# A change to a kernel

A Trainium2 kernel in raw Bass. Each change is traced through the code before it is run; then its result is given, and at the end why.

## The kernel

This version passes the check below. Parts that the changes do not touch are left out, as marked.

~~~python
import concourse.bass as bass
from concourse import mybir
from contextlib import ExitStack
def moe_program(nc, x, cond, q_right, gate, W_in, b_in, W_gate, b_gate, W1, b1, W2, b2, W_out, b_out, out):
    f32, f16, bf16, i32 = mybir.dt.float32, mybir.dt.float16, mybir.dt.bfloat16, mybir.dt.int32
    ALU, ACT, AX = mybir.AluOpType, mybir.ActivationFunctionType, mybir.AxisListType
    P = 128
    N, D = x.shape
    E, _, F = W1.shape
    KD, KF = D // P, F // P
    NT = N // P
    K = 2
    TS = 256
    H = TS // P
    NTILE = (K * N + E * (TS - 1)) // TS
    NA = NTILE * H
    CH = D // 4
    NCOND = cond.shape[0]
    XG = 4
    NG = NT // XG
    NP = NT // 2
    LG = 2
    LQ4 = 4
    LT = NT // LG
    zbuf = nc.dram_tensor("z_by_token", (N, 2 * D), f16, kind="Internal").ap()
    ybuf = nc.dram_tensor("y_by_choice", (K * N + NTILE * TS, D), f32, kind="Internal").ap()
    ctx = ExitStack()
    with ctx:
        def sb(name, shape, dt):
            return ctx.enter_context(nc.sbuf_tensor(name, shape, dt))
        def sem(name):
            return ctx.enter_context(nc.semaphore(name))
        bank = [ctx.enter_context(nc.psum_tensor(f"bank{i}", [P, 512], f32)) for i in range(8)]
        FB = [bank[i] for i in (0, 1, 6, 7)]
        XB = [bank[i] for i in (2, 3)]
        YB = [bank[i] for i in (4, 5)]
        LB = [bank[i] for i in (6, 7)]
        TB = [bank[i] for i in (2, 3)]
        ZB = [bank[i] for i in (0, 1, 4, 5)]
        w1s = sb("w1s", [P, E, 2, KD, F], f16)
        w2s = sb("w2s", [P, E, 2, KF, D], f16)
        ident = sb("ident", [P, P], f32)
        ident16 = sb("ident16", [P, P], f16)
        ones = sb("ones", [P, P], f32)
        ones16 = sb("ones16", [P, P], f16)
        ones3 = sb("ones3", [3, P], bf16)
        before = sb("before", [P, P], f16)
        mask = sb("mask", [P, CH], f32)
        iota_row = sb("iota_row", [P, P], f32)
        iota_e = sb("iota_e", [P, E], f32)
        t16 = sb("t16", [P, NT], f16)
        iota16 = sb("iota16", [P, P, 2], f16)
        widx = sb("widx", [P, K, 2], f32)
        dhalf = sb("dhalf", [P, 2 * K, NA], f32)
        dsum = sb("dsum", [P, NA], f32)
        pad_row = sb("pad_row", [P, NA], f32)
        scan_keep = sb("scan_keep", [P, E, NT], f32)
        qsrc = sb("qsrc", [P, 4 + NCOND + 1], f32)
        wgr = sb("wgr", [P, KD, E], f32)
        brow = sb("brow", [E * KF + KD, P], f32)
        bgr = sb("bgr", [1, E], f32)
        b2b = sb("b2b", [P, E, D], f32)
        boutb = sb("boutb", [P, D], f32)
        wout = sb("wout", [P, KD, D], f32)
        lq = sb("lq", [P, 4, 4], f32)
        rq = sb("rq", [P, 4, 4], f32)
        coef = sb("coef", [P, 4, 4], f32)
        ctmp = sb("ctmp", [P, 4, 4], f32)
        nrm = sb("nrm", [P, 8, 2], f32)
        qsq = sb("qsq", [P, 16], f32)
        wg = sb("wg", [P, KD, P // LQ4], f32)
        bT = sb("bT", [P, E * KF + KD], f32)
        bg = sb("bg", [P, E], f32)
        front1 = w1s[:, 1:E].bitcast(f32).rearrange("p e l k f -> p (e l k f)")
        front2 = w2s[:, 1:E].bitcast(f32).rearrange("p e l k f -> p (e l k f)")
        def cut1(at, n, pattern, **sizes):
            return front1[:, at:at + n].rearrange(pattern, **sizes)
        def cut2(at, n, pattern, **sizes):
            return front2[:, at:at + n].rearrange(pattern, **sizes)
# ... lines 80 to 91 left out
        TE = NT * E
# ... lines 93 to 98 left out
        mx = sb("mx", [P, 6, NT], f32)
        route = sb("route", [P, K, NT], f32)
        cnt = sb("cnt", [P, 8, E], f32)
        cnti = sb("cnti", [P, 2, E], i32)
# ... lines 103 to 112 left out
        src = sb("src", [P, 2, NA], i32)
        tile_e = sb("tile_e", [1, NTILE], i32)
        te = front2[0:1, 8192:8192 + 2 * NTILE * E].rearrange("p (s a e) -> p s a e", s=2, a=NTILE)
        zss = sb("zss", [P, NT // 2], f32)
        xmax = sb("xmax", [P, NG + 2], f32)
# ... lines 118 to 137 left out
        kk = sb("kk", [P, 6, E], f32)
        cbits = sb("cbits", [P, 3, 2, E], i32)
        b1p = sb("b1p", [P, E, KF], f32)
        b1sq = sb("b1sq", [P, E, KF], f32)
        zj = sb("zj", [P, 2 * D], bf16)
        RAW = KD * F
        region = sb("region", [P, (3 * KF + 2 * KD) * TS + 4 * H * D + 2 * RAW], f32)
        midf = region[:, 0:KF * TS].rearrange("p (b c) -> p b c", b=4)
        xs = region[:, KF * TS:(KF + 2 * KD) * TS].bitcast(f16).rearrange("p (s l k t) -> p s l k t", s=2, l=2, k=KD)
        xsr = region[:, KF * TS:(KF + 2 * KD) * TS].bitcast(f16).rearrange("p (s m t) -> p s m t", s=2, m=2 * KD)
        mids = region[:, (KF + 2 * KD) * TS:(3 * KF + 2 * KD) * TS].bitcast(f16).rearrange(
            "p (s l b c) -> p s l b c", s=2, l=2, b=4)
        RG = (3 * KF + 2 * KD) * TS
        gx = region[:, RG:RG + 2 * H * D].bitcast(f16).rearrange("p (s h d) -> p s h d", s=2, h=H)
        ysb = region[:, RG + 2 * H * D:RG + 4 * H * D].rearrange("p (s h d) -> p s h d", s=2, h=H)
        RR = RG + 4 * H * D
        raw1 = region[:, RR:RR + RAW].rearrange("p (k f) -> p k f", k=KD)
# ... lines 155 to 157 left out
        CT = 2
        NS = NT // CT
        SF = CT * K * D
        fin1 = w1s[:, 1:E].bitcast(f32).rearrange("p e l k f -> p (e l k f)")
        fin2 = w2s[:, 1:E].bitcast(f32).rearrange("p e l k f -> p (e l k f)")
        NF1 = (E - 1) * KD * F // SF
        def pairs(i):
            at = fin1[:, i * SF:(i + 1) * SF] if i < NF1 else fin2[:, (i - NF1) * SF:(i - NF1 + 1) * SF]
            return at.rearrange("p (t k d) -> p t k d", t=CT, k=K)
        ztok, y1r = (fin2[:, (NS - NF1 + i) * SF:(NS - NF1 + i + 1) * SF].rearrange(
            "p (s t d) -> p s t d", s=2, t=CT) for i in range(2))
        zt = fin2[:, (NS - NF1 + 2) * SF:(NS - NF1 + 3) * SF].rearrange("p (s t k c) -> p s t k c", s=2, t=CT, k=KD)
        XC = NT // 4
# ... lines 171 to 173 left out
        def residual(i):
            c, q = divmod(i, XC // CT)
            return xres[c][:, q * CT * D:(q + 1) * CT * D].rearrange("p (t d) -> p t d", t=CT)
# ... lines 177 to 230 left out
        s_mh, s_mq = sem("mid_high"), sem("mid_split")
        s_yp, s_ys = sem("y_product"), sem("y_ready")
        s_sc = [sem(f"rows_scattered{i}") for i in range(2)]
        s_yi = [sem(f"pairs_loaded{i}") for i in range(NS)]
        s_y1 = sem("first_choice_scaled")
        s_z = sem("choices_mixed")
# ... lines 237 to 248 left out
        def quarter(j, i):
            if i < 2:
                return raw1[:, i, :], w1s[:, j, 0, i, :], w1s[:, j, 1, i, :], s12[:, j, 0:1].bitcast(f32)
            k = slice((i - 2) * KF // 2, (i - 1) * KF // 2)
            return tuple(a.rearrange("p k d -> p (k d)") for a in (raw2[:, k], w2s[:, j, 0, k], w2s[:, j, 1, k])
                         ) + (s12[:, j, 1:2].bitcast(f32),)
        def later(i, n):
            return not isinstance(i, int) or i >= n
        GT = NT * P * K // TS // E
        def tiles(eng, step):
            for a in range(GT):
                step(a, a % 2, 0, a)
            with eng.Fori(1, E - 1) as g:
                for t in range(GT):
                    step(g * GT + t, t % 2, g, t)
            for a in range((E - 1) * GT, NTILE):
                step(a, a % 2, a // GT, a % GT)
        def combine(step):
            for i in range(NS):
                step(i, i % 2)
        XB0 = 30
        @block.sync
        def _(sp):
# ... lines 272 to 280 left out
            sp.dma_start(wgr[:], W_gate.rearrange("(k p) n -> p k n", p=P)).then_inc(s_small, 16)
            sp.dma_start(brow[0:E * KF, :], b1.rearrange("e (c p) -> (e c) p", p=P)).then_inc(s_small, 16)
            sp.dma_start(brow[E * KF:E * KF + KD, :], b_in.rearrange("(k p) -> k p", p=P)).then_inc(s_small, 16)
            sp.dma_start(bgr[:], b_gate.rearrange("(a e) -> a e", a=1)).then_inc(s_small, 16)
            for g in range(1, NG):
# ... lines 286 to 288 left out
            def load_w1(j):
                e = sp.value_load(order_i[0:1, j:j + 1], min_val=0, max_val=E - 1)
                if j:
                    sp.wait_ge(s_wl, 4 * j - 2)
                sp.dma_start(raw1[:], W1[bass.ds(e, 1)].rearrange("e (k p) f -> p (e k) f", p=P)).then_inc(s_w1, 16)
            def load_w2(j):
                e = sp.value_load(order_i[0:1, j:j + 1], min_val=0, max_val=E - 1)
                if j:
                    sp.wait_ge(s_wl, 4 * j)
                sp.dma_start(raw2[:], W2[bass.ds(e, 1)].rearrange("e (k p) f -> p (e k) f", p=P)).then_inc(s_w2, 16)
                sp.dma_start(b2b[:, j, :], b2[bass.ds(e, 1), :].rearrange("e d -> (e d)").partition_broadcast(P)
                             ).then_inc(s_w2, 16)
            def turn(a):
                sp.wait_ge(s_g[a % 2], 16 * H * ((a + 1) // 2))
                if a >= 2:
                    sp.wait_ge(s_mp, 4 * (a - 1))
                for h in range(H):
                    sp.dma_start(xsr[:, a % 2, :, h * P:(h + 1) * P], gx[:, a % 2, h, :], transpose=True
                                 ).then_inc(s_xd[a % 2], 16)
            def load_residual():
                sp.wait_ge(s_wl, 4 * E)
                sp.wait_ge(s_yp, N // TS + 1)
                for c in range(4):
                    sp.dma_start(xres[c].rearrange("p (t d) -> p t d", t=XC), x_t[:, c * XC:(c + 1) * XC, :]
                                 ).then_inc(s_xf[c], 16)
            def store_z(i):
                sp.wait_ge(s_zlo, i + 1)
                sp.dma_start(z_t[:, 2 * i:2 * i + 2, :], zst[:, i % 4].rearrange("p t l d -> p t (l d)")
                             ).then_inc(s_zst[i % 4], 16)
# ... lines 318 to 327 left out
            load_w2(1)
            for a in range(NTILE):
                if a + 2 < NTILE:
                    turn(a + 2)
                j = a // GT + 2
                if a % GT == 1 and j < E:
                    load_w1(j)
                if a % GT == 2 and j < E:
                    load_w2(j)
                if a == XB0 - 3:
                    load_residual()
            sp.wait_ge(s_sc[0], 16 * H * ((NTILE + 1) // 2))
            sp.wait_ge(s_sc[1], 16 * H * (NTILE // 2))
            for i in range(NS):
                sp.dma_start(pairs(i), y_t[:, i * CT:(i + 1) * CT]).then_inc(s_yi[i], 16)
            sp.wait_ge(s_st, 16 * NS)
        @block.gpsimd
        def _(pool):
            chain = [0]
            def link(ins):
                chain[0] += 1
                ins.then_inc(s_pc, 1)
                pool.wait_ge(s_pc, chain[0])
            g = nc.gpsimd
            link(g.memset(ident[:], 0.0))
# ... lines 353 to 366 left out
            g.memset(wg[:], 0.0)
            g.iota(iota_row[:], [[1, P]], base=0, channel_multiplier=0, allow_small_or_imprecise_dtypes=True)
            g.iota(iota_e[:], [[1, E]], base=-E, channel_multiplier=0, allow_small_or_imprecise_dtypes=True)
            g.iota(t16[:], [[0, 2], [P, NT // 2]], base=1, channel_multiplier=1, allow_small_or_imprecise_dtypes=True)
            g.iota(iota16[:], [[1, P], [0, 2]], base=0, channel_multiplier=0, allow_small_or_imprecise_dtypes=True)
            g.iota(widx[:], [[1, K], [K * N // 2, 2]], base=0, channel_multiplier=0,
                   allow_small_or_imprecise_dtypes=True)
            g.iota(pad_row[:], [[P, NA]], base=K * N + 2, channel_multiplier=1,
                   allow_small_or_imprecise_dtypes=True)
            link(g.memset(scan_keep[:], 1.0))
            g.memset(scan_keep[:, :, 0:1], 0.0).then_inc(s_const, 1)
            def table(j):
                e = pool.value_load(order_i[0:1, j:j + 1], min_val=0, max_val=E - 1)
                pool.wait_ge(s_s, j + 1)
                hx = hf[:, 0:1]
                u, low, k2, k3, k4, k5 = (kk[:, i, j:j + 1] for i in range(6))
                link(g.tensor_copy(h12[:, j, :], hw[:, j, :]))
                link(g.tensor_scalar(u, h12[:, j, 0:1], hx, None, ALU.add))
                link(g.tensor_scalar(low, u, hbr[:, 1, j:j + 1], 0.0, ALU.subtract, ALU.max))
                link(g.tensor_scalar(k2, low, hbr[:, 2, j:j + 1], -1.0, ALU.subtract, ALU.mult))
                link(g.tensor_scalar(k3, h12[:, j, 0:1], k2, hzf[:, 1:2], ALU.add, ALU.add))
                link(g.tensor_scalar(k4, h12[:, j, 1:2], k2, 127.0 - 77.0, ALU.subtract, ALU.add))
                link(g.tensor_scalar(k5, k2, 127.0, None, ALU.add))
                link(g.tensor_scalar(cbits[:, :, 0, j:j + 1], kk[:, 3:6, j:j + 1], 1.0, 254.0, ALU.max, ALU.min))
                link(g.tensor_scalar(cbits[:, :, 1, j:j + 1], cbits[:, :, 0, j:j + 1], float(1 << 23), None,
                                     ALU.mult))
                g.tensor_tensor(b1p[:, j, :], bT[:, 0:E * KF].rearrange("p (e c) -> p e c", e=E)[
                    :, bass.ds(e, 1), :].rearrange("p e c -> p (e c)"),
                    cbits[:, 2, 1, j:j + 1].bitcast(f32).to_broadcast([P, KF]), ALU.mult).then_inc(s_tab, 1)
            def gather(a):
                for h in range(H):
                    at = src[:, 1, a * H + h:a * H + h + 1]
                    g.indirect_dma_start(out=gx[:, a % 2, h, :], out_offset=None, in_=zbuf,
                                         in_offset=bass.IndirectOffsetOnAxis(ap=at, axis=0)
                                         ).then_inc(s_g[a % 2] if a else s_f[h], 16)
            def scatter(a):
                pool.wait_ge(s_ys, a + 1)
                for h in range(H):
                    at = dst[:, a * H + h:a * H + h + 1]
                    g.indirect_dma_start(out=ybuf, out_offset=bass.IndirectOffsetOnAxis(ap=at, axis=0),
                                         in_=ysb[:, a % 2, h, :], in_offset=None).then_inc(s_sc[a % 2], 16)
            pool.wait_ge(s_idx, 1)
            for q in range(4):
                pool.wait_ge(s_zst[q], 16 * (NT // 8))
            gather(0)
            gather(1)
            pool.wait_ge(s_ho, 1)
            table(0)
            for a in range(NTILE):
                if a + 2 < NTILE:
                    if a == 0:
                        pool.wait_ge(s_r0p, 1)
                    else:
                        pool.wait_ge(s_xd[a % 2], 16 * H * ((a + 1) // 2))
                    gather(a + 2)
                if a % GT == 2 and a // GT + 1 < E:
                    table(a // GT + 1)
                if a:
                    scatter(a - 1)
            scatter(NTILE - 1)
            for i in range(NS):
                pool.wait_ge(s_o, i + 1)
                pool.dma_start(out_t[:, i * CT:(i + 1) * CT, :], residual(i)).then_inc(s_st, 16)
        @block.scalar
        def _(act):
            s = nc.scalar
            act.wait_ge(s_n2, 1)
            s.activation(nrm[:, 1, :], nrm[:, 0, :], ACT.Sqrt).then_inc(s_root, 1)
            def copy_xt(i):
                act.wait_ge(s_xtp, i + 1)
                s.activation(xt_sb[:, i].rearrange("p t k c -> p (t k c)"), TB[i % 2][:], ACT.Copy
                             ).then_inc(s_xt, 1)
            def exp(g):
                act.wait_ge(s_ml, g + 1)
                t = slice(g * LT, (g + 1) * LT)
                s.activation(ex[:, t], dl[:, t], ACT.Exp).then_inc(s_exp, 1)
            def z_out(i):
                act.wait_ge(s_zpr, i + 1)
                if i >= 4:
                    act.wait_ge(s_zst[i % 4], 16 * (i // 4))
                s.activation(zst[:, i % 4, :, 0, :], ZB[i % 4][:].rearrange("p (t d) -> p t d", t=2), ACT.Copy,
                             scale=sx[:, 0:1].bitcast(f32)).then_inc(s_zc, 1)
            def z_squares(i):
                act.wait_ge(s_zc, i + 1)
                if i:
                    act.wait_ge(s_zsq, i)
                s.activation(zj[:].rearrange("p (t d) -> p t d", t=2), zst[:, i % 4, :, 0, :], ACT.Square,
                             accum_out=zss[:, i:i + 1]).then_inc(s_zsq, 1)
            def w1_squares(j):
                act.wait_ge(s_w1, 16 * (j + 1))
                s.activation(w1s[:, j, 0].rearrange("p k f -> p (k f)"), raw1.rearrange("p k f -> p (k f)"),
                             ACT.Square, accum_out=wss[:, 0:1]).then_inc(s_sq1, 1)
            def w2_squares(j):
                act.wait_ge(s_w2, 32 * (j + 1))
                s.activation(w2s[:, j, 0].rearrange("p k f -> p (k f)"), raw2.rearrange("p k f -> p (k f)"),
                             ACT.Square, accum_out=wss[:, 1:2]).then_inc(s_sq2, 1)
            def piece(j, i):
                act.wait_ge(s_s, j + 1)
                raw, high, _, scale = quarter(j, i)
                s.activation(high, raw, ACT.Copy, scale=scale).then_inc(s_wh, 1)
            def copy_logits(g):
                act.wait_ge(s_lgp, g + 1)
                s.activation(lgt[:, g], LB[g][:], ACT.Copy).then_inc(s_lgc, 1)
            for i in range(NP // 2):
                copy_xt(i)
            copy_logits(0)
            for i in range(NP // 2, NP):
                copy_xt(i)
                if i == 9:
                    act.wait_ge(s_we, 1)
                    s.activation(zj[:], weff.rearrange("p k d -> p (k d)"), ACT.Square,
                                 accum_out=bss[:, E + 1:E + 2]).then_inc(s_wsq, 1)
            exp(0)
            copy_logits(1)
            act.wait_ge(s_sx, 1)
            act.wait_ge(s_wsq, 1)
            z_out(0)
            exp(1)
# ... lines 485 to 492 left out
            for i in range(4):
                piece(0, i)
            act.wait_ge(s_te, 1)
            act.wait_ge(s_ho, 1)
            act.wait_ge(s_r0p, 1)
            s.activation(xsr[:, 0, 0:KD].rearrange("p m t -> p (m t)"), XB[0][:].bitcast(f16)[:, 0:KD * TS], ACT.Copy
                         ).then_inc(s_r0h, 1)
            def tile(a, par, j):
                r = act.value_load(tile_e[0:1, a:a + 1], min_val=0, max_val=E - 1)
                if a % GT == 0 and j < E:
                    act.wait_ge(s_tab, j + 1)
                for b in range(4):
                    act.wait_ge(s_mp, a * 4 + (b + 1))
                    if a:
                        act.wait_ge(s_mq, a * 4 + (b - 3))
                    for c in range(2):
                        f = 2 * b + c
                        m = s.activation(midf[:, b, c * TS:(c + 1) * TS], FB[b][:, c * TS:(c + 1) * TS], ACT.Relu,
                                         bias=b1p[:, bass.ds(r, 1), f:f + 1].rearrange("p e c -> p (e c)"),
                                         scale=cbits[:, 0, 1, bass.ds(r, 1)].bitcast(f32))
                    m.then_inc(s_mf, 1)
                if j + 1 < E:
                    if a % GT == 0:
                        w1_squares(j + 1)
                        w2_squares(j + 1)
                    if 0 < a % GT < 3:
                        for i in range(2):
                            piece(j + 1, 2 * (a % GT - 1) + i)
            for a in range(NTILE):
                tile(a, a % 2, a // GT)
            def copy_mix(i, par):
                act.wait_ge(s_zp, i + 1)
                if i >= 2:
                    act.wait_ge(s_op, i - 1)
                s.activation(zt[:, par].rearrange("p t k c -> p (t k c)"), bank[par][:], ACT.Copy).then_inc(s_zt, 1)
            def scale_first(i, par):
                act.wait_ge(s_yi[i], 16)
                if i >= 2:
                    act.wait_ge(s_z, i - 1)
                for t in range(CT):
                    m = s.activation(y1r[:, par, t, :], pairs(i)[:, t, 0, :], ACT.Copy,
                                     scale=route[:, 0, i * CT + t:i * CT + t + 1])
                m.then_inc(s_y1, 1)
                if i >= 1:
                    copy_mix(i - 1, 1 - par)
            combine(scale_first)
            copy_mix(NS - 1, (NS - 1) % 2)
        @block.vector
        def _(dve):
            v = nc.vector
            chain = [0]
            def link(ins):
                chain[0] += 1
                ins.then_inc(s_dc, 1)
                dve.wait_ge(s_dc, chain[0])
            def bc(ap, shape):
                return ap.to_broadcast(shape)
            dve.wait_ge(s_q, 16 * 6)
            link(v.tensor_tensor(qsq[:, 0:4 + NCOND], qsrc[:, 0:4 + NCOND], qsrc[:, 0:4 + NCOND], ALU.mult))
            v.tensor_reduce(nrm[:, 2, 0:1], qsq[:, 0:4], AX.X, ALU.add)
            link(v.tensor_reduce(nrm[:, 2, 1:2], qsq[:, 4:4 + NCOND], AX.X, ALU.add))
            v.tensor_scalar(nrm[:, 0, :], nrm[:, 2, :], 1e-8, None, ALU.add).then_inc(s_n2, 1)
            LQ = [[0, -1, -2, -3], [1, 0, -3, 2], [2, 3, 0, -1], [3, -2, 1, 0]]
            RQ = [[0, 1, 2, 3], [-1, 0, -3, 2], [-2, 3, 0, -1], [-3, -2, 1, 0]]
            for table, first, signs in ((lq, 4, LQ), (rq, 0, RQ)):
                for i in range(4):
                    for j in range(4):
                        q = signs[i][j]
                        last = v.tensor_scalar(table[:, i, j:j + 1], qsrc[:, first + abs(q):first + abs(q) + 1],
                                               -1.0 if q < 0 else 1.0, None, ALU.mult)
            last.then_inc(s_lr, 1)
            dve.wait_ge(s_lr, 1)
            for m in range(4):
# ... lines 566 to 587 left out
            dve.wait_ge(s_btp, 1)
            v.tensor_copy(bT[:], bank[7][:, 0:E * KF + KD]).then_inc(s_bt, 1)
            dve.wait_ge(s_bt, 1)
            v.tensor_copy(binrep[:], bc(bT[:, E * KF:E * KF + KD].unsqueeze(2), [P, KD, P])).then_inc(s_rep, 1)
            dve.wait_ge(s_win, 16 * 2)
            for q in range(3):
# ... lines 594 to 601 left out
            def powers(j, at):
                dve.wait_ge(s_sp, j + 1)
                link(v.tensor_copy(wn[:, j], at))
                link(v.tensor_scalar(hw[:, j], wn[:, j].bitcast(i32), 24, None, ALU.logical_shift_right))
                link(v.tensor_scalar(hk[:, j], hw[:, j], -1.0, 204.0, ALU.mult, ALU.add))
                v.tensor_scalar(s12[:, j], hk[:, j], 23, None, ALU.logical_shift_left).then_inc(s_s, 1)
                dve.wait_ge(s_s, j + 1)
            def piece(j, i):
                raw, high, low, scale = quarter(j, i)
                dve.wait_ge(s_wh, 4 * j + i + 1)
                v.scalar_tensor_tensor(low, raw, scale, high, ALU.mult, ALU.subtract).then_inc(s_wl, 1)
            link(v.tensor_tensor(b1sq[:].rearrange("p e c -> p (e c)"), bT[:, 0:E * KF], bT[:, 0:E * KF], ALU.mult))
            link(v.tensor_tensor(binsq[:], bT[:, E * KF:E * KF + KD], bT[:, E * KF:E * KF + KD], ALU.mult))
            v.tensor_reduce(bss[:, E:E + 1], binsq[:], AX.X, ALU.add)
            v.tensor_reduce(bss[:, 0:E], b1sq[:], AX.X, ALU.add).then_inc(s_bsq, 1)
            def x_max(g):
                dve.wait_ge(s_x[g], 16)
                v.tensor_reduce(xmax[:, g:g + 1], xin[:, g * XG:(g + 1) * XG].rearrange("p t d -> p (t d)"), AX.X,
                                ALU.max, apply_absolute_value=True).then_inc(s_xmx, 1)
            for g in range(2):
                x_max(g)
# ... lines 623 to 633 left out
            def x_top():
                dve.wait_ge(s_xm1, 1)
                v.tensor_reduce(xtop[:], bank[5][0:1, 0:P], AX.X, ALU.max).then_inc(s_xm2, 1)
            def z_scale():
                dve.wait_ge(s_xm3, 1)
                v.tensor_copy(sqo[:, 1:1 + E], bank[5][:, 256:256 + E])
                link(v.tensor_scalar(zbd[:, 0:1], bank[5][:, 192:193], 2.0 * D, None, ALU.mult))
                link(v.tensor_tensor(zbd[:, 1:2], zbd[:, 0:1], bank[5][:, 257 + E:258 + E], ALU.mult))
                link(v.scalar_tensor_tensor(zbd[:, 2:3], bank[5][:, 256 + E:257 + E], 2.0, zbd[:, 1:2], ALU.mult,
                                            ALU.add))
                link(v.tensor_scalar(hz[:], zbd[:, 2:3].bitcast(i32), 24, None, ALU.logical_shift_right))
                link(v.tensor_scalar(sx[:, 1:2], hz[:], -1.0, 204.0, ALU.mult, ALU.add))
                v.tensor_scalar(sx[:, 0:1], sx[:, 1:2], 23, None, ALU.logical_shift_left).then_inc(s_sx, 1)
                dve.wait_ge(s_sx, 1)
            def exponents():
                v.tensor_scalar(ho[:, 1:1 + E], sqo[:, 1:1 + E].bitcast(i32), 24, None, ALU.logical_shift_right)
                link(v.tensor_copy(hzf[:, 0:1], hz[:]))
                v.tensor_copy(hf[:, 1:1 + E], ho[:, 1:1 + E])
                v.tensor_scalar(hzf[:, 1:2], hzf[:, 0:1], 127.0 - 154.0, None, ALU.add)
                link(v.tensor_scalar(hzf[:, 2:3], hzf[:, 0:1], -77.0, None, ALU.add))
            def z_low(i):
                dve.wait_ge(s_zc, i + 1)
                for t in range(2):
                    last = v.scalar_tensor_tensor(zst[:, i % 4, t, 1, :], ZB[i % 4][:, t * D:(t + 1) * D],
                                                  sx[:, 0:1].bitcast(f32), zst[:, i % 4, t, 0, :], ALU.mult,
                                                  ALU.subtract)
                last.then_inc(s_zlo, 1)
# ... lines 661 to 665 left out
                def wide(i):
                    return bc(mx[:, i, t].unsqueeze(2), T3)
# ... lines 668 to 708 left out
            link(v.tensor_scalar(cnti[:, 0, :], incl[:, :, NT - 1], float(TS - 1), None, ALU.add))
            link(v.tensor_scalar(cnti[:, 1, :], cnti[:, 0, :], TS.bit_length() - 1, None, ALU.logical_shift_right))
            link(v.tensor_copy(cnt[:, 3, :], cnti[:, 1, :]))
            link(v.tensor_tensor(etmp[:], pre[:], bc(cnt[:, 3, :].unsqueeze(1), E8), ALU.mult))
            link(v.tensor_reduce(cnt[:, 4, :], etmp[:], AX.X, ALU.add))
            link(v.tensor_scalar(cnt[:, 5, :], cnt[:, 4, :], float(TS), None, ALU.mult))
            link(v.tensor_tensor(sv[:], sv[:], bc(cnt[:, 5, :].unsqueeze(2), [P, E, NT]), ALU.add))
            link(v.tensor_tensor(ohs[:], oh[:], bc(sv[:].rearrange("p e t -> p t e").unsqueeze(1), [P, K, NT, E]),
# ... lines 717 to 724 left out
            NB = NT // 2
# ... lines 726 to 738 left out
            link(v.tensor_tensor(cnt[:, 6, :], cnt[:, 4, :], cnt[:, 3, :], ALU.add))
            link(v.tensor_tensor(te[:, 0], bc(iota_row[0:1, 0:NTILE].unsqueeze(2), [1, NTILE, E]),
                                 bc(cnt[0:1, 6, :].unsqueeze(1), [1, NTILE, E]), ALU.is_ge))
            link(v.tensor_reduce(te[:, 1, :, 0], te[:, 0], AX.X, ALU.add))
            v.tensor_scalar(tile_e[:], te[:, 1, :, 0], float(E - 1), None, ALU.min).then_inc(s_te, 1)
            exponents()
            link(v.tensor_tensor(etmp[:], pick[:], bc(hf[:, 1:1 + E].unsqueeze(1), E8), ALU.mult))
# ... lines 746 to 777 left out
            link(v.tensor_scalar(mx[:, 3, :], mx[:, 2, :], 1.0, None, ALU.add))
            link(v.reciprocal(route[:, 0, :], mx[:, 3, :]))
            v.tensor_tensor(route[:, 1, :], route[:, 0, :], mx[:, 2, :], ALU.mult)
            def y_out(a, par):
                r = dve.value_load(tile_e[0:1, a:a + 1], min_val=0, max_val=E - 1)
                dve.wait_ge(s_yp, a + 1)
                if a >= 2:
                    dve.wait_ge(s_sc[par], a // 2 * (16 * H))
                for h in range(H):
                    last = v.scalar_tensor_tensor(ysb[:, par, h, :], YB[par][:, h * D:(h + 1) * D],
                                                  cbits[:, 1, 1, bass.ds(r, 1)].bitcast(f32),
                                                  b2b[:, bass.ds(r, 1), :].rearrange("p e d -> p (e d)"),
                                                  ALU.mult, ALU.add)
                last.then_inc(s_ys, 1)
            def tile(a, par, j):
                for b in range(4):
                    dve.wait_ge(s_mf, a * 4 + (b + 1))
                    v.tensor_copy(mids[:, par, 0, b, :], midf[:, b, :]).then_inc(s_mh, 1)
                    dve.wait_ge(s_mh, a * 4 + (b + 1))
                    v.tensor_tensor(mids[:, par, 1, b, :], midf[:, b, :], mids[:, par, 0, b, :],
                                    ALU.subtract).then_inc(s_mq, 1)
                    if b == 2 and a % GT == 1 and j + 1 < E:
                        powers(j + 1, XB[0][:, 0:2])
                if 0 < a % GT < 3 and j + 1 < E:
                    for i in range(2):
                        piece(j + 1, 2 * (a % GT - 1) + i)
                if a:
                    y_out(a - 1, 1 - par)
            def add_bias(i):
                c, q = divmod(i, NS // 4)
                if q == 0:
                    dve.wait_ge(s_xf[c], 16)
                v.tensor_tensor(residual(i), residual(i), bc(boutb[:].unsqueeze(1), [P, CT, D]), ALU.add
                                ).then_inc(s_xb, 1)
            dve.wait_ge(s_te, 1)
            dve.wait_ge(s_r0p, 1)
            v.tensor_copy(xsr[:, 0, KD:2 * KD].rearrange("p m t -> p (m t)"), XB[1][:].bitcast(f16)[:, 0:KD * TS]
                          ).then_inc(s_r0l, 1)
            dve.wait_ge(s_tab, 1)
            dve.wait_ge(s_late, 16 * 2)
            for a in range(NTILE):
                tile(a, a % 2, a // GT)
                for i in range(2 * (a - XB0), 2 * (a - XB0) + 2):
                    if 0 <= i < NS:
                        add_bias(i)
            y_out(NTILE - 1, 0)
            def finish(i, par):
                dve.wait_ge(s_op, i + 1)
                dve.wait_ge(s_xb, i + 1)
                v.tensor_tensor(residual(i), bank[2 + par][:].rearrange("p (t d) -> p t d", t=CT), residual(i),
                                ALU.add).then_inc(s_o, 1)
            def mix(i, par):
                dve.wait_ge(s_y1, i + 1)
                if i >= 2:
                    dve.wait_ge(s_zp, i - 1)
                for t in range(CT):
                    last = v.scalar_tensor_tensor(ztok[:, par, t, :], pairs(i)[:, t, 1, :],
                                                  route[:, 1, i * CT + t:i * CT + t + 1], y1r[:, par, t, :],
                                                  ALU.mult, ALU.add)
                last.then_inc(s_z, 1)
                if i >= 2:
                    finish(i - 2, par)
            combine(mix)
            finish(NS - 2, 0)
            finish(NS - 1, 1)
        @block.tensor
        def _(pe):
            mm, tr = nc.tensor.matmul, nc.tensor.transpose
            NR = E * KF + KD
            pe.wait_ge(s_const, 1)
            pe.wait_ge(s_small, 16 * 4)
            tr(bank[7][:, 0:NR], brow[:], ident[0:NR, 0:NR]).then_inc(s_btp, 1)
            def x_pair(i):
                g = 2 * i // XG
                pe.wait_ge(s_x[g], 16)
                if i >= 2:
                    pe.wait_ge(s_xt, i - 1)
                for t in range(2):
                    for k in range(KD):
                        last = tr(TB[i % 2][:, (t * KD + k) * P:(t * KD + k + 1) * P],
                                  xin[:, 2 * i + t, k * P:(k + 1) * P], ident[:])
                last.then_inc(s_xtp, 1)
            def logits_half(g):
                pe.wait_ge(s_xt, (g + 1) * NP // 2)
                for k in range(KD):
                    for q in range(LQ4):
                        t = g * LT + q * (LT // LQ4)
                        last = mm(LB[g][q * (P // LQ4):(q + 1) * (P // LQ4), :], wg[:, k, :],
                                  xt_t[:, t:t + LT // LQ4, k, :], start=(k == 0), stop=(k == KD - 1))
                last.then_inc(s_lgp, 1)
            def logits_t(g):
                pe.wait_ge(s_lgc, g + 1)
                for b in range(LT // LQ4):
                    last = tr(LB[g][:, b * P:(b + 1) * P], lgt[:, g, b * P:(b + 1) * P], ident[:])
                last.then_inc(s_lgt, 1)
            def z_pair(i):
                if i >= 4:
                    pe.wait_ge(s_zlo, i - 3)
                if i == 3:
                    pe.wait_ge(s_sx, 1)
                mm(ZB[i % 4][:], ones3[:], bin3[:], start=True, stop=False, skip_group_check=True)
                for t in range(2):
                    for k in range(KD):
                        last = mm(ZB[i % 4][:, t * D:(t + 1) * D], xt_sb[:, i, t, k, :], weff[:, k, :],
                                  start=False, stop=(k == KD - 1), skip_group_check=True)
                last.then_inc(s_zpr, 1)
            def rows_of_slots(k):
                pe.wait_ge(s_ohu, k + 1)
                pe.wait_ge(s_oh, k + 1)
                for t in range(NT):
                    half, i = divmod(t, NT // 2)
                    m = 2 * k + half
                    last = mm(bank[7][:, m * NA:(m + 1) * NA], ohb[:, k, t // 2, :, t % 2],
                              oha[:, k, t // 2, :, t % 2], start=(i == 0), stop=(i == NT // 2 - 1))
                last.then_inc(s_ohp, 1)
# ... lines 893 to 896 left out
            for ki in range(KD):
                for kj in range(KD):
                    mm(bank[1][:, ki * D:(ki + 1) * D], rt[:, kj, ki * P:(ki + 1) * P], winr[:, kj, :],
                       start=(kj == 0), stop=(kj == KD - 1))
            for kd in range(KD):
                for kj in range(KD):
                    last = mm(bank[6][:, kd * D:(kd + 1) * D], winr[:, kj, kd * P:(kd + 1) * P], rt[:, kj, :],
                              start=(kj == 0), stop=(kj == KD - 1))
            last.then_inc(s_wep, 1)
# ... lines 906 to 908 left out
            for ki in range(KD):
                for kd in range(KD):
                    mm(bank[7][:, 128 + ki * E:128 + (ki + 1) * E], wefft[:, kd, ki * P:(ki + 1) * P], wgr[:, kd, :],
                       start=(kd == 0), stop=(kd == KD - 1))
            pe.wait_ge(s_rep, 1)
            for kd in range(KD):
                mm(bank[7][:, 192:192 + E], binrep[:, kd, :], wgr[:, kd, :], start=(kd == 0), stop=False)
            mm(bank[7][:, 192:192 + E], ones[0:1, :], bgr[:], start=False, stop=True).then_inc(s_wgp, 1)
            for i in range(6, 8):
                x_pair(i)
            def norms(j, at):
                pe.wait_ge(s_sq1, j + 1)
                pe.wait_ge(s_sq2, j + 1)
                mm(at, ones[:], wss[:], start=True, stop=True).then_inc(s_sp, 1)
            pe.wait_ge(s_wg, 1)
            pe.wait_ge(s_b3, 1)
# ... lines 925 to 935 left out
            pe.wait_ge(s_wsq, 1)
            mm(bank[5][:, 256:256 + E + 2], ones[:], bss[:], start=True, stop=True)
            mm(bank[5][:, 192:193], ones[0:1, :], xtop[:], start=True, stop=True).then_inc(s_xm3, 1)
            z_pair(0)
            logits_t(1)
            for i in range(1, NP):
                z_pair(i)
                if i == 2:
                    pe.wait_ge(s_m, LG)
                    m_et = m16[:].rearrange("p e t -> p (e t)")
                    mm(TB[0][:, 0:E * NT], before[:], m_et, start=True, stop=True)
                    mm(TB[0][:, E * NT:2 * E * NT], ones16[:], m_et, start=True, stop=True).then_inc(s_rank, 1)
                if i == 11:
                    rows_of_slots(0)
                if i == 12:
                    norms(0, TB[1][:, 0:2])
                if i == 13:
                    rows_of_slots(1)
            pe.wait_ge(s_zn, 1)
            tr(LB[0][0:1, 0:P], zmax[:, 0:1], ident[:]).then_inc(s_zt1, 1)
            pe.wait_ge(s_zt2, 1)
            mm(LB[0][:, 0:1], ones[0:1, :], ztop[:], start=True, stop=True).then_inc(s_zm, 1)
            def w1_at(e, l, k, c):
                return w1s[:, bass.ds(e, 1), l, k, c * P:(c + 1) * P].rearrange("p e f -> p (e f)")
            def w2_at(e, l, c):
                return w2s[:, bass.ds(e, 1), l, c, :].rearrange("p e f -> p (e f)")
            def first_layer(a, par, e, count, rank=None):
                if isinstance(a, int) and a == 0:
                    pe.wait_ge(s_r0h, 1)
                    pe.wait_ge(s_r0l, 1)
                else:
                    pe.wait_ge(s_xd[par], count * (16 * H))
                for b in range(4):
                    if later(a, 1):
                        pe.wait_ge(s_mf, a * 4 + (b - 3))
                    for c in range(2):
                        o = FB[b][:, c * TS:(c + 1) * TS]
                        for k in range(KD):
                            w = w1_at(e, 0, k, 2 * b + c)
                            mm(o, w, xs[:, par, 0, k, :], start=(k == 0), stop=False)
                            mm(o, w, xs[:, par, 1, k, :], start=False, stop=False)
                            last = mm(o, w1_at(e, 1, k, 2 * b + c), xs[:, par, 0, k, :], start=False,
                                      stop=(k == KD - 1))
                    last.then_inc(s_mp, 1)
                    if b == 1 and rank is not None:
                        norms(rank, XB[0][:, 0:2])
            def second_layer(a, par, e):
                if later(a, 2):
                    pe.wait_ge(s_ys, a - 1)
                for b in range(4):
                    pe.wait_ge(s_mq, a * 4 + (b + 1))
                    for c in range(2):
                        f = 2 * b + c
                        for l, w in ((0, 0), (1, 0), (0, 1)):
                            for h in range(H):
                                last = mm(YB[par][:, h * D:(h + 1) * D],
                                          mids[:, par, l, b, c * TS + h * P:c * TS + (h + 1) * P], w2_at(e, w, f),
                                          start=(f == 0 and l == 0 and w == 0 and h == 0),
                                          stop=(f == KF - 1 and w == 1), skip_group_check=True)
                last.then_inc(s_yp, 1)
            def expert(a):
                return pe.value_load(tile_e[0:1, bass.ds(a, 1)], min_val=0, max_val=E - 1)
            def tile(a, par, g, t):
                e = expert(a)
                if t == 0 and (not isinstance(a, int) or g < E):
                    pe.wait_ge(s_wl, g * 4 + 4)
                split = not isinstance(a, int) or g + 1 < E
                first_layer(a, par, e, g * (GT // 2) + (t + 1) // 2, g + 1 if t == 1 and split else None)
                if later(a, 1):
                    last = expert(a - 1)
                    if t == 2 and split:
                        pe.wait_ge(s_s, g + 2)
                    second_layer(a - 1, 1 - par, last)
            pe.wait_ge(s_ho, 1)
            for h in range(H):
                pe.wait_ge(s_f[h], 16)
                for m in range(2 * KD):
                    at = m % KD * TS + h * P
                    last = tr(XB[m // KD][:].bitcast(f16)[:, at:at + P], gx[:, 0, h, m * P:(m + 1) * P], ident16[:])
            last.then_inc(s_r0p, 1)
            pe.wait_ge(s_te, 1)
            tiles(pe, tile)
            second_layer(NTILE - 1, 0, expert(NTILE - 1))
            def project(i, par):
                pe.wait_ge(s_zt, i + 1)
                if i >= 2:
                    pe.wait_ge(s_o, i - 1)
                for t in range(CT):
                    for k in range(KD):
                        last = mm(bank[2 + par][:, t * D:(t + 1) * D], zt[:, par, t, k, :], wout[:, k, :],
                                  start=(k == 0), stop=(k == KD - 1))
                last.then_inc(s_op, 1)
            def mix_t(i, par):
                pe.wait_ge(s_z, i + 1)
                if i >= 2:
                    pe.wait_ge(s_zt, i - 1)
                for t in range(CT):
                    for k in range(KD):
                        last = tr(bank[par][:, (t * KD + k) * P:(t * KD + k + 1) * P],
                                  ztok[:, par, t, k * P:(k + 1) * P], ident[:])
                last.then_inc(s_zp, 1)
                if i >= 1:
                    project(i - 1, 1 - par)
            combine(mix_t)
            project(NS - 1, (NS - 1) % 2)
_ARGS = ['x', 'cond_256', 'L0_cond_q_right', 'L0_cond_spectral_gate', 'L0_ffn_W_in', 'L0_ffn_b_in', 'L0_ffn_W_gate',
         'L0_ffn_b_gate', 'L0_ffn_W1', 'L0_ffn_b1', 'L0_ffn_W2', 'L0_ffn_b2', 'L0_ffn_W_out', 'L0_ffn_b_out']
def kernel(**inputs):
    import numpy as _np
    import concourse.bacc as _bacc
    from concourse import mybir as _mybir
    from concourse.bass_utils import run_bass_kernel_spmd as _run
    nc = _bacc.Bacc("TRN2", target_bir_lowering=False, num_devices=1)
    arrays, args = {}, []
    for name in _ARGS:
        a = _np.ascontiguousarray(inputs[name])
        if name == 'x':
            a = a.reshape(-1, a.shape[-1])
        if name == 'L0_cond_spectral_gate':
            a = a.reshape(1, -1)
        arrays[f"in_{name}"] = a
        args.append(nc.dram_tensor(f"in_{name}", a.shape, _mybir.dt.from_np(a.dtype), kind="ExternalInput").ap())
    shape = _np.shape(inputs['x'])
    out = nc.dram_tensor("out_0", (shape[0] * shape[1], shape[2]), _mybir.dt.float32, kind="ExternalOutput").ap()
    moe_program(nc, *args, out)
    r = _run(nc, [arrays], core_ids=[0])
    return r.results[0]["out_0"].reshape(shape)
~~~

## The check

Each version is built for the chip and then run in the instruction-level simulator with its race detector on. The run must end, and the outputs must be finite and agree with the reference within bounds. A version can fail by a data race, a semaphore race, a deadlock, NaN or inf, wrong values, a read of memory that it has not written, or a refusal by the build. The simulator fills memory that was never written with NaN and refuses most reads of bytes that still belong to an earlier tile.

## Change 1, to the kernel above

~~~diff
--- before.py
+++ after.py
@@ -35,6 +35,7 @@
         XB = [bank[i] for i in (2, 3)]
         YB = [bank[i] for i in (4, 5)]
         LB = [bank[i] for i in (6, 7)]
+        LASTB = [bank[i] for i in (4, 3)]
         TB = [bank[i] for i in (2, 3)]
         ZB = [bank[i] for i in (0, 1, 4, 5)]
         w1s = sb("w1s", [P, E, 2, KD, F], f16)
@@ -400,8 +401,8 @@
                                          in_offset=bass.IndirectOffsetOnAxis(ap=at, axis=0)
                                          ).then_inc(s_g[a % 2] if a else s_f[h], 16)
             def scatter(a):
-                pool.wait_ge(s_ys, a + 1)
                 for h in range(H):
+                    pool.wait_ge(s_ys, a + 1 + h * (a == NTILE - 1))
                     at = dst[:, a * H + h:a * H + h + 1]
                     g.indirect_dma_start(out=ybuf, out_offset=bass.IndirectOffsetOnAxis(ap=at, axis=0),
                                          in_=ysb[:, a % 2, h, :], in_offset=None).then_inc(s_sc[a % 2], 16)
@@ -528,11 +529,10 @@
             def scale_first(i, par):
                 act.wait_ge(s_yi[i], 16)
                 if i >= 2:
-                    act.wait_ge(s_z, i - 1)
+                    act.wait_ge(s_z, (i - 1) * CT)
                 for t in range(CT):
-                    m = s.activation(y1r[:, par, t, :], pairs(i)[:, t, 0, :], ACT.Copy,
-                                     scale=route[:, 0, i * CT + t:i * CT + t + 1])
-                m.then_inc(s_y1, 1)
+                    s.activation(y1r[:, par, t, :], pairs(i)[:, t, 0, :], ACT.Copy,
+                                 scale=route[:, 0, i * CT + t:i * CT + t + 1]).then_inc(s_y1, 1)
                 if i >= 1:
                     copy_mix(i - 1, 1 - par)
             combine(scale_first)
@@ -820,21 +820,27 @@
                 for i in range(2 * (a - XB0), 2 * (a - XB0) + 2):
                     if 0 <= i < NS:
                         add_bias(i)
-            y_out(NTILE - 1, 0)
+            r = dve.value_load(tile_e[0:1, NTILE - 1:NTILE], min_val=0, max_val=E - 1)
+            dve.wait_ge(s_sc[0], NTILE // 2 * (16 * H))
+            for h in range(H):
+                dve.wait_ge(s_yp, NTILE + h)
+                v.scalar_tensor_tensor(ysb[:, 0, h, :], LASTB[h][:, 0:D],
+                                       cbits[:, 1, 1, bass.ds(r, 1)].bitcast(f32),
+                                       b2b[:, bass.ds(r, 1), :].rearrange("p e d -> p (e d)"), ALU.mult, ALU.add
+                                       ).then_inc(s_ys, 1)
             def finish(i, par):
                 dve.wait_ge(s_op, i + 1)
                 dve.wait_ge(s_xb, i + 1)
                 v.tensor_tensor(residual(i), bank[2 + par][:].rearrange("p (t d) -> p t d", t=CT), residual(i),
                                 ALU.add).then_inc(s_o, 1)
             def mix(i, par):
-                dve.wait_ge(s_y1, i + 1)
                 if i >= 2:
                     dve.wait_ge(s_zp, i - 1)
                 for t in range(CT):
-                    last = v.scalar_tensor_tensor(ztok[:, par, t, :], pairs(i)[:, t, 1, :],
+                    dve.wait_ge(s_y1, i * CT + t + 1)
+                    v.scalar_tensor_tensor(ztok[:, par, t, :], pairs(i)[:, t, 1, :],
                                                   route[:, 1, i * CT + t:i * CT + t + 1], y1r[:, par, t, :],
-                                                  ALU.mult, ALU.add)
-                last.then_inc(s_z, 1)
+                                                  ALU.mult, ALU.add).then_inc(s_z, 1)
                 if i >= 2:
                     finish(i - 2, par)
             combine(mix)
@@ -979,6 +985,17 @@
                     last.then_inc(s_mp, 1)
                     if b == 1 and rank is not None:
                         norms(rank, XB[0][:, 0:2])
+            def last_rows(e):
+                pe.wait_ge(s_ys, NTILE - 2)
+                pe.wait_ge(s_mq, NTILE * 4)
+                for h in range(H):
+                    for f in range(KF):
+                        b, c = divmod(f, 2)
+                        for l, w in ((0, 0), (1, 0), (0, 1)):
+                            last = mm(LASTB[h][:, 0:D],
+                                      mids[:, 0, l, b, c * TS + h * P:c * TS + (h + 1) * P], w2_at(e, w, f),
+                                      start=(f == 0 and l == 0 and w == 0), stop=(f == KF - 1 and w == 1))
+                    last.then_inc(s_yp, 1)
             def second_layer(a, par, e):
                 if later(a, 2):
                     pe.wait_ge(s_ys, a - 1)
@@ -1015,7 +1032,7 @@
             last.then_inc(s_r0p, 1)
             pe.wait_ge(s_te, 1)
             tiles(pe, tile)
-            second_layer(NTILE - 1, 0, expert(NTILE - 1))
+            last_rows(expert(NTILE - 1))
             def project(i, par):
                 pe.wait_ge(s_zt, i + 1)
                 if i >= 2:
@@ -1026,10 +1043,10 @@
                                   start=(k == 0), stop=(k == KD - 1))
                 last.then_inc(s_op, 1)
             def mix_t(i, par):
-                pe.wait_ge(s_z, i + 1)
                 if i >= 2:
                     pe.wait_ge(s_zt, i - 1)
                 for t in range(CT):
+                    pe.wait_ge(s_z, i * CT + t + 1)
                     for k in range(KD):
                         last = tr(bank[par][:, (t * KD + k) * P:(t * KD + k + 1) * P],
                                   ztok[:, par, t, k * P:(k + 1) * P], ident[:])
~~~

### Trace

1. The diff, in order.
- `LASTB` names bank 4 and bank 3.
- `scatter` waits on `s_ys` inside the h loop, one higher for h = 1 of the last tile.
- `scale_first` increments `s_y1` per t, and its `s_z` wait becomes `(i - 1) * CT`.
- The final `y_out(NTILE - 1, 0)` on vector becomes an inline loop that reads `LASTB[h]`, waits on `s_yp` per h and increments `s_ys` per h.
- `mix` waits on `s_y1` per t and increments `s_z` per t.
- `last_rows` replaces the last `second_layer`: h is outermost, with one bank and one `s_yp` increment per h.
- `mix_t` waits on `s_z` per t.

2. Sizes. `CT` halves of width D fill one 512-column bank, so D = 256 and KD = 2. Four b times two c give KF = 8. `add_bias` runs from XB0 = 30, and `turn`/`GT` use t up to 2 or more. N = 4096 and E = 8 fit all of this: NT = 32, NS = 16, GT = 4, NTILE = (8192 + 2040)//256 = 39. The last tile is a = 38 with parity 0, which matches the old `y_out(NTILE - 1, 0)`. Every formula below needs only that NTILE is odd.

3. `s_yp` counts. Tiles 0 to 37 each give one through `second_layer`, so the count is 38. `last_rows` raises it to 39 after h = 0 and 40 after h = 1. Vector waits `NTILE + h`, which is 39 and then 40. Its previous wait, in `y_out(37, 1)`, is for 38. `load_residual` waits for 17, long before. Only PE increments it, and matmuls complete in program order, so 39 means that the whole h = 0 chain has landed.

4. `s_ys` counts. `y_out(37)` brings it to 38; the inline loop brings 39 and 40. For a < 38 the pool waits a + 1 twice, and the second wait is already met. For a = 38 it waits 39, then 40, so each scatter reads a written half of `ysb[:, 0, h, :]`. `last_rows` waits `NTILE - 2` = 37, which `y_out(36)` meets: tile 36 was the last user of bank 4. The old call waited a - 1 = 37, the same number.

5. Can vector overwrite `ysb[:, 0]` while the scatter of tile 36 still reads it? It waits `s_sc[0]` at `NTILE // 2 * (16 * H)` = 19 * 32 = 608. Even tiles 0 to 36 are 19 tiles of two 16-increment DMAs, exactly 608. Tile 38's scatters cannot contribute to that count early, since they need `s_ys` 39, which follows the wait. SP's final wait is 16 * 2 * 20 = 640, which both last DMAs must finish to reach.

6. Bank 3 is the new place. Who used it before?
- `copy_xt` read TB[1], and `norms(0, TB[1][:, 0:2])` wrote it; both precede the row transposes into `XB[1]`.
- Vector read those transposes in `v.tensor_copy(xsr[:, 0, KD:2 * KD]...)`, which signals `s_r0l`; PE waits on that in `first_layer` at a = 0.
- Later norms go to `XB[0]`, bank 2, and so does the `powers(j + 1, XB[0][:, 0:2])` read.
- No printed line of the tile loop touches bank 3.

So the first matmul of h = 1 finds it free. The left-out lines cannot fall between, because the tile bodies are printed whole.

7. Who touches bank 3 next? `project(1)` writes `bank[3]` after `s_zt` reaches 2. That count passes through ACT's `s_zp` wait, `mix_t`, `s_z`, `s_y1` and `s_yi[0]`, and SP issues those loads only after `s_sc[0]` = 640. The h = 1 scatter needs `s_ys` 40, which vector posts after reading bank 3. The order is closed.

8. Do engines meet in one bank during the tail? While PE fills bank 3, vector may read bank 4 for h = 0. While PE fills bank 4, vector may still be in `y_out(37)` on bank 5. ACT's Relu reads are on banks 0, 1, 6 and 7. All are different banks, and the Trainium skill's PSUM page calls accesses to different banks clean.

9. Accumulation. Each h has 8 * 3 = 24 matmuls into one 256-column output. `start` is true only at f = 0, (0, 0); `stop` is true only at f = 7, w = 1, the 24th. The skill's PSUM page says that a first matmul with `first_mm` clears the bits over its whole bank and quadrants; here each group has its own bank, so neither clears the other. Missing `skip_group_check` therefore leaves ordinary nonoverlapping groups. Earlier groups in bank 4 that used the flag resemble those in banks 0 and 1 (`z_pair`), where `first_layer` then opens groups without the flag.

10. Operands of `last_rows`. `s_mq` is awaited at 39 * 4 = 156, tile 38's last b, so all `mids[:, 0]` halves are written. The index `c * TS + h * P` and the product set (0,0), (1,0), (0,1) match `second_layer`. For f = 5, b = 2 and c = 1, the same pairing. Does waiting for 156 first stall anything? ACT and vector need only `first_layer(38)`, which PE issued before `second_layer(37)`; vector's `y_out(37)` gets `s_yp` 38 from that too. No cycle.

11. The inline vector code. `r` is loaded from `tile_e[0:1, 38:39]`, as `y_out` did with integer a. The operands are one PSUM tensor, a pointer scalar in SBUF and an SBUF tensor, with SBUF output, as in `y_out`. `r` shadows nothing that `finish` or `mix` reads.

12. `s_y1` and `s_z`. ACT's increments for (i, t) reach 2i + t + 1; vector waits exactly that. At i = 0: 1, 2; at i = 7: 15, 16; at i = 15: 31, 32. Vector's increments reach the same values, and `mix_t` waits them. ACT reuses `y1r[:, par]` at i with `s_z` >= 2(i - 1), which is mix(i - 2) complete: i = 2 waits 2, i = 15 waits 28. Missing a rescale of any other `s_z` or `s_y1` wait would be a fault; the printed waits on both are only these three.

13. `mix` order. The `s_zp` wait i - 1 still precedes the write of `ztok[:, par]`. For i = 0 and 1 there is none, and the write is behind `s_y1`, hence behind `s_yi`. `pairs(i)[:, t, 1, :]` is ordered by ACT's `s_yi[i]` wait before its `s_y1` increment. Since `ztok` lies over `w2s`, `last_rows` must be done reading: the first `s_y1` follows `s_sc` 640 and so `s_yp` 40.

14. `mix_t` writes `bank[par]` in halves. Its `s_zt` wait i - 1 stays ahead of the loop, so ACT's copy of i - 2 is over; `s_zp` still comes after both halves. At i = 0 the bank's last Relu read precedes `s_mq` 156. Could the combine loop jam? At a middle trip, i = 5: `mix(5)` needs `s_zp` 4, `finish(3)` needs `s_op` 4 from `project(3)`, issued within `mix_t(4)`; `mix_t(4)` needs `s_z` 10 from `mix(4)`, already issued. It advances, through i = 15 and the two trailing finishes.

15. Weighing. No fault was found. The riskiest new access is the h = 1 chain into bank 3, closed by `pe.wait_ge(s_r0l, 1)` before it and by the `s_sc[0]` wait ahead of the pair loads after it. The rescaled counters agree at every trip examined. The forecast is that the version passes.

Verdict before the run: it passes the check (chance of passing: 93 in 100).

### Result

The version passed the check.

## Why change 1 passed

A near version failed with a data race:

~~~text
PsumBankConflict: PSUM bank conflict (core 0): DVE READ(bank4) and the earlier PE WRITE(bank4) both use PSUM bank 4, partitions 0-31, and nothing orders them: the earlier instruction is PE instruction #4013 and engine DVE is only synchronized with PE instructions through #3991.
Prior Instruction I-15450 :  PE Matmult out=[dt.float32@bank4_set+256:[[512, 128], [1, 256]]] in=[dt.float16@w2s_set:R[PE_tmp_15418][[32768, 128], [1, 256]], dt.float16@region_set+8064:[[26624, 128], [1, 128]]] start_tensor_calc=False stop_tensor_calc=False tile_size=(128, 128) tile_position=(0, 0) 
[cut]
~~~

From that version to this one:

~~~diff
--- before.py
+++ after.py
@@ -36,4 +36,5 @@
         YB = [bank[i] for i in (4, 5)]
         LB = [bank[i] for i in (6, 7)]
+        LASTB = [bank[i] for i in (4, 3)]
         TB = [bank[i] for i in (2, 3)]
         ZB = [bank[i] for i in (0, 1, 4, 5)]
@@ -824,5 +825,5 @@
             for h in range(H):
                 dve.wait_ge(s_yp, NTILE + h)
-                v.scalar_tensor_tensor(ysb[:, 0, h, :], YB[0][:, h * D:(h + 1) * D],
+                v.scalar_tensor_tensor(ysb[:, 0, h, :], LASTB[h][:, 0:D],
                                        cbits[:, 1, 1, bass.ds(r, 1)].bitcast(f32),
                                        b2b[:, bass.ds(r, 1), :].rearrange("p e d -> p (e d)"), ALU.mult, ALU.add
@@ -992,8 +993,7 @@
                         b, c = divmod(f, 2)
                         for l, w in ((0, 0), (1, 0), (0, 1)):
-                            last = mm(YB[0][:, h * D:(h + 1) * D],
+                            last = mm(LASTB[h][:, 0:D],
                                       mids[:, 0, l, b, c * TS + h * P:c * TS + (h + 1) * P], w2_at(e, w, f),
-                                      start=(f == 0 and l == 0 and w == 0 and h == 0),
-                                      stop=(f == KF - 1 and w == 1), skip_group_check=True)
+                                      start=(f == 0 and l == 0 and w == 0), stop=(f == KF - 1 and w == 1))
                     last.then_inc(s_yp, 1)
             def second_layer(a, par, e):
~~~

The riskiest place is the last tile's tail. Vector starts on half h = 0 once `dve.wait_ge(s_yp, NTILE + h)` sees 39, and PE goes straight on with the h = 1 matmuls. No wait orders that read against those writes.

What keeps it right is `LASTB = [bank[i] for i in (4, 3)]`: h = 0 is in bank 4 and h = 1 in bank 3, so the two engines overlap on different banks.

The near version put both halves in `YB[0]`, bank 4. Its message names a PE write at `bank4_set+256`, which is h = 1 since D = 256, and a DVE read of bank 4. DVE is synchronized with PE only through #3991, while the write is #4013. The read is likely the h = 0 `scalar_tensor_tensor`; its operands are cut off. Disjoint columns did not help.

The rule comes from the message and from the Trainium skill's PSUM page: two engines may not touch one bank and 32-partition quadrant unordered, even at different columns.

Separate banks also give each half its own accumulation group, hence `start` without `h == 0`. Bank 3 is free: the reader of `XB[1]` signals `s_r0l`, on which PE waits, and `project(1)` comes only after the final scatters. Per-half evacuation on a chip is not run.

The trace in hindsight. The forecast was right. Step 8 decided it: PE on bank 3 while vector reads bank 4. Steps 6 and 7 closed bank 3 before and after.

Recounted: 39 tiles, `s_yp` 39 and 40, `s_sc[0]` 608 and 640, `s_mq` 156, 24 matmuls per half, last `s_z` wait in `scale_first` 28.

Step 2 takes N = 4096 by fitting, since the shapes are not printed. The message supports E = 8: a w2s row of 32768 elements is E * 2 * 8 * 256.

Step 6 rests on the printed tile bodies for bank 3; it needs no left-out line. The pass settles, for the simulator only, the doubts over bank 3 reuse and the rescaled `s_y1` and `s_z` counts.

To carry over. When a PSUM result is handed over in halves so that one engine reads the first while PE still writes the second, check that the halves are in different banks or different 32-partition quadrants, not just different columns, and that a new bank's earlier reader and next writer are both ordered.
